# A change to a kernel

A Trainium2 kernel in Tile. Each change is traced through the code before it is run; then its result is given, and at the end why.

## The inputs

From the reference program:

~~~python
kernel_name = 'mk_decoder_postln_d2_seqx_r8_83b1b7'
~~~

The reference program's inputs, by name, type and shape:

~~~text
x: float32 [8, 128, 512]
ctx_4096: float32 [8, 128, 512]
L0_attn_Wq: float32 [512, 512]
L0_attn_bq: float32 [512]
L0_attn_Wk: float32 [512, 512]
L0_attn_bk: float32 [512]
L0_attn_Wv: float32 [512, 512]
L0_attn_bv: float32 [512]
L0_attn_Wo: float32 [512, 512]
L0_attn_bo: float32 [512]
L0_ffn_base_W: float32 [512, 512]
L0_ffn_gate_W: float32 [28, 512]
L0_ffn_lora_A: float32 [28, 8, 512]
L0_ffn_lora_B: float32 [28, 512, 8]
L1_attn_Wqkv: float32 [1536, 512]
L1_attn_q_ln_w: float32 [512]
L1_attn_q_ln_b: float32 [512]
L1_attn_k_ln_w: float32 [512]
L1_attn_k_ln_b: float32 [512]
L1_attn_Wout: float32 [512, 512]
L1_xattn_Wq: float32 [1536, 512]
L1_xattn_Wk: float32 [384, 512]
L1_xattn_Wv: float32 [384, 512]
L1_xattn_Wo: float32 [512, 1536]
L1_ffn_A: float32 [8, 16, 512]
L1_ffn_B: float32 [8, 512, 16]
L1_ffn_Wr: float32 [8, 512]
L1_ffn_br: float32 [8]
~~~

## The kernel

This version passes the check below. Parts that the changes do not touch are left out, as marked.

~~~python
import math
from contextlib import ExitStack
import numpy as np
import concourse.bass as bass
import concourse.tile as tile
from concourse import mybir
from concourse.masks import make_identity
from concourse._compat import with_exitstack
F32 = mybir.dt.float32
AF = mybir.ActivationFunctionType
ALU = mybir.AluOpType
AX = mybir.AxisListType
PSUM = bass.MemoryType.PSUM
P = 128
B, S, D = 8, 128, 512
NC = D // P
H, HD = 32, 16
E0, R0 = 28, 8
XH, KV, XD = 16, 4, 96
G = XH // KV
H1, R1 = 8, 16
TOPK = int(2 * math.log(S))
EPS = 1e-5
SCALE = 1.0 / math.sqrt(HD)
BIG = -1e30
C_CAUSAL, C_REL, C_HEAD = 0, P, 2 * P
N_MASK = 2 * P + 2
T_A, T_AS, T_IA, T_IB = 0, P, 2 * P, 3 * P
T_W, T_V, T_VS, T_JA, T_JB = 4 * P, 6 * P, 8 * P, 10 * P, 12 * P
N_DFT = 14 * P
def bc(ap, shape):
    return ap.to_broadcast(shape)
@with_exitstack
def decoder(ctx: ExitStack, tc: tile.TileContext, a: dict, out: bass.AP):
    nc = tc.nc
    glob = ctx.enter_context(tc.tile_pool(name="glob", bufs=1))
    xp = ctx.enter_context(tc.tile_pool(name="xp", bufs=10))
# ... lines 38 to 50 stand in the diff
        n = src.shape[1]
        nc.sync.dma_start(t[:, :n], src)
        return t
    def weight4(key):
        return weight(key).rearrange("p (c o) -> p c o", c=NC)
    ident = glob.tile([P, P], F32, tag="ident", name="ident")
    make_identity(nc, ident)
    neghalf = glob.tile([P, 1], F32, tag="neghalf", name="neghalf")
    nc.gpsimd.memset(neghalf, -0.5)
    masks = glob.tile([P, N_MASK], F32, tag="masks", name="masks")
    vecs = glob.tile([P, 2, NC], F32, tag="vecs", name="vecs")
    wf1 = glob.tile([P, NC * (H1 + H1 * R1) + D], F32, tag="wf1", name="wf1")
    br_bc = glob.tile([P, H1], F32, tag="br_bc", name="br_bc")
    causal = masks[:, C_CAUSAL : C_CAUSAL + P]
    rel = masks[:, C_REL : C_REL + P]
    pair = masks[:, C_HEAD : C_HEAD + 2]
    def mm_acc(ps, pairs):
        n = len(pairs)
        for i, (l, r) in enumerate(pairs):
            nc.tensor.matmul(ps, lhsT=l, rhs=r, start=(i == 0), stop=(i == n - 1))
    def normalize(dst, src, name):
        st = sm.tile([P, 6], F32, tag="bnst", name=f"st_{name}")
        nc.vector.bn_stats(st, src)
        mv = sm.tile([P, 2], F32, tag="bnmv", name=f"mv_{name}")
        nc.vector.bn_aggr(mv, st)
        ve = sm.tile([P, 1], F32, tag="ve", name=f"ve_{name}")
        nc.vector.tensor_scalar(ve, mv[:, 1:2], EPS, None, ALU.add)
        rs = sm.tile([P, 1], F32, tag="rs", name=f"rs_{name}")
        nc.gpsimd.tensor_tensor(rs, ve, neghalf, ALU.pow)
        nc.vector.tensor_scalar(dst, src, mv[:, 0:1], rs, ALU.subtract, ALU.mult)
    def add_norm(x_old, ps, name):
        r = xp.tile([P, D], F32, tag="x", name=f"x_{name}")
        nc.vector.tensor_tensor(r, ps, x_old, ALU.add)
        normalize(r, r, name)
        return r
    def transposed(src, n, width, dst, name, engines):
        for i0 in range(0, n, 4):
            k = min(4, n - i0)
            pt = bank(f"pt_{name}_{i0}")
            for i in range(k):
                nc.tensor.transpose(
                    pt[:width, i * P : (i + 1) * P],
                    src[:, (i0 + i) * width : (i0 + i + 1) * width],
                    ident,
                )
            o = dst[:, i0 : i0 + k, :]
            s = pt[:width, : k * P].rearrange("w (k t) -> w k t", k=k)
            if engines[(i0 // 4) % len(engines)] == "v":
                nc.vector.tensor_copy(o, s)
            else:
                nc.scalar.copy(o, s)
    def padded(v):
        return v[:, :, 0:3:2, :]
    class Heads16:
        def __init__(self, pool, units, bias, o_dst, name):
            self.pool, self.units, self.o_dst, self.name = pool, units, o_dst, name
            s = [banks(f"s_{name}_{i}") for i in range(2)]
            for u, (qT, kbd, _) in enumerate(units):
                for r in range(4):
                    rows = slice(32 * r, 32 * r + 32)
                    nc.tensor.matmul(
                        s[r // 2][:, r % 2, u * 256 : (u + 1) * 256],
                        lhsT=qT[rows, :], rhs=kbd[rows], start=True, stop=True,
                    )
            self.e = pool.tile([P, 16, P], F32, tag="e", name=f"e_{name}", bufs=2)
            self.m = sm.tile([P, 16], F32, tag="m", name=f"m_{name}")
            self.su = sm.tile([P, 16], F32, tag="su_a", name=f"su_{name}")
            for i in range(2):
                h = slice(8 * i, 8 * i + 8)
                bias(self.e[:, h, :], s[i], 2 * i)
                nc.vector.tensor_reduce(self.m[:, h], self.e[:, h, :], AX.X, ALU.max, negate=True)
        def exps(self, half):
            for i in range(8 * half, 8 * half + 8):
                nc.scalar.activation(
                    self.e[:, i, :], self.e[:, i, :], AF.Exp,
# ... lines 126 to 132 stand in the diff
            self.rb = self.pool.tile([P, 2, 8, HD], F32, tag="rb", name=f"rb_{self.name}", bufs=2)
            nc.gpsimd.tensor_copy(
                self.rb.rearrange("p u (r x) d -> p u r x d", r=4),
                bc(rc.rearrange("p (r u x) -> p u r x", r=4, u=2).unsqueeze(4), [P, 2, 4, 2, HD]),
            )
        def out(self):
            o = bank(f"o_{self.name}")
            for u, (_, _, v) in enumerate(self.units):
                for x in range(2):
                    for r in range(4):
                        nc.tensor.matmul(
                            o[32 * r : 32 * r + 32, u * P : (u + 1) * P],
                            lhsT=v[:, 48 * r + 16 * x : 48 * r + 16 * x + 32],
                            rhs=self.pT[:, 4 * r + 2 * u + x, :], start=(x == 0), stop=(x == 1),
                        )
            for u in range(2):
                nc.tensor.transpose(
                    o[:, (2 + u) * P : (3 + u) * P], self.rb[:, u].rearrange("p h d -> p (h d)"), ident
                )
            o4 = o.rearrange("p (x u q) -> p x u q", x=2, u=2)
# ... lines 153 to 198 stand in the diff
        late.extend(rest)
        while len(late) > lag:
# ... lines 201 to 212 stand in the diff
                return t, [lambda f=f: nc.sync.dma_start(t[:, f], a[key][:, f]) for f in range(NC)]
            def tokens(p):
                t = ap.tile([P, NC, 2 * P], F32, tag="xT", name=f"xT0_{p}")
                nc.sync.dma_start(t, a["xT"][:, p])
                return t
            nc.sync.dma_start(vecs, a["vecs"])
            wq, wq_parts = by_columns("L0_Wq")
            wk, wk_parts = by_columns("L0_Wk")
            wq_parts[0]()
            xts = [tokens(0)]
            wk_parts[0]()
            nc.sync.dma_start(masks, a["masks"])
            wv = weight4("L0_Wv")
# ... lines 226 to 229 left out
            xts.append(tokens(1))
            wo = weight4("L0_Wo")
            for b in range(B):
                xs[b] = xp.tile([P, D], F32, tag="x", name=f"x_in_{b}")
                nc.sync.dma_start(xs[b], a["x"][b])
            nc.sync.dma_start(dft, a["dft"])
            for b in range(B):
                ct = l0.tile([P, D], F32, tag=f"ct{b}", name=f"ct_{b}")
                nc.sync.dma_start(ct, a["ctx"][b])
                cts.append(ct)
# ... lines 240 to 243 left out
            nc.sync.dma_start(wf1, a["F1"])
            nc.sync.dma_start(br_bc, a["F1_br"].partition_broadcast(P))
            vs = []
            def new_values(p):
                v = ap.tile([P, 2, H // 2, 3, HD], F32, tag="v", name=f"v0_{p}")
                nc.gpsimd.memset(v[:, :, :, 1, :].rearrange("p j a d -> p (j a) d"), 0.0)
                vs.append(v)
            def values(p, j):
                pv = bank(f"pv0_{p}_{j}")
                mm_acc(pv, [(xts[p][:, c, j * P : (j + 1) * P], wv[:, c, :]) for c in range(NC)])
                by_head = lambda t: t.rearrange("p (a x d) -> p a x d", x=2, d=HD)
                nc.vector.tensor_tensor(padded(vs[p][:, j]), by_head(pv), by_head(bqkv[:, 0, :]), ALU.add)
            def queries_keys(p, f):
                pqk = bank(f"pqk0_{p}_{f}")
                mm_acc(pqk[:, : 2 * P], [(wq[:, f, c, :], xts[p][:, c, :]) for c in range(NC)])
                qT = ap.tile([P, 2 * P], F32, tag="qT", name=f"qT0_{p}_{f}")
                nc.scalar.activation(qT, pqk[:, : 2 * P], AF.Identity, bias=bq4[:, f : f + 1], scale=SCALE)
                mm_acc(pqk[:, 2 * P :], [(wk[:, f, c, :], xts[p][:, c, :]) for c in range(NC)])
                kbd = ap.tile([P, 2, 2 * P], F32, tag="kbd", name=f"kbd0_{p}_{f}")
# ... lines 263 to 275 left out
            def projection(b, oT):
                po = bank(f"po0_{b}")
                mm_acc(po, [(oT[:, b % 2, c, :], wo[:, c, :]) for c in range(NC)])
                nc.gpsimd.tensor_tensor(xs[b], xs[b], bqkv[:, 1, :], ALU.add)
                xs[b] = add_norm(xs[b], po, f"a0_{b}")
            nc.vector.tensor_scalar(bq4, vecs[:, 0, :], SCALE, None, ALU.mult)
            NP = B // 2
            steps = [(p, f) for p in range(NP) for f in range(NC)]
            oTs = []
            prev = None
            qk = queries_keys(0, 0)
            new_values(0)
            values(0, 0)
            for n, (p, f) in enumerate(steps):
                if f == 0:
                    oTs.append(ap.tile([P, 2, NC, P], F32, tag="oT", name=f"oT0_{p}"))
                qT, kbd = qk
                units = []
                for j in range(2):
                    toks = slice(j * P, (j + 1) * P)
                    v = vs[p][:, j].rearrange("p a x d -> p (a x d)")[:, f * 192 : (f + 1) * 192]
                    units.append((qT[:, toks], kbd[:, :, toks], v))
                now = Heads16(ap, units, causal_bias, oTs[p][:, :, f, :], f"a0_{p}_{f}")
                now.exps(0)
                if n + 1 < len(steps):
                    qk = queries_keys(*steps[n + 1])
                if prev:
                    prev.turn()
                now.exps(1)
                if f == 0:
                    values(p, 1)
                    if p + 2 < NP:
                        xts.append(tokens(p + 2))
                elif f == NC - 1:
                    if p + 1 < NP:
                        new_values(p + 1)
                        values(p + 1, 0)
                elif p:
                    projection(2 * p - 3 + f, oTs[p - 1])
                if prev:
                    prev.out()
                prev = now
            prev.turn()
            prev.out()
            for j in range(2):
                projection(B - 2 + j, oTs[NP - 1])
# ... lines 322 to 329 stand in the diff
                nc.tensor.matmul(pa, lhsT=dft[:, T_A : T_A + P], rhs=x, start=True, stop=True)
                xa = cp.tile([P, D], F32, tag="xa", name=f"xa_{b}")
                nc.scalar.copy(xa, pa)
                pb = banks(f"pb_{b}")
                for i, t0 in enumerate((T_A, T_AS)):
                    nc.tensor.matmul(pb[:, i, :], lhsT=dft[:, t0 : t0 + P], rhs=ct, start=True, stop=True)
                pr = cp.tile([P, 2, D], F32, tag="pr", name=f"pr_{b}")
                nc.vector.tensor_tensor(pr, pb, bc(xa.unsqueeze(1), [P, 2, D]), ALU.mult)
                pc = bank(f"pc_{b}")
                for i in range(NC):
                    cols = slice(i * P, (i + 1) * P)
                    mm_acc(pc[:, cols], [(pr[:, 0, cols], dft[:, T_IA : T_IA + P]), (pr[:, 1, cols], dft[:, T_IB : T_IB + P])])
                co = cp.tile([P, NC, P], F32, tag="co", name=f"co_{b}")
                nc.scalar.copy(co.rearrange("p c t -> p (c t)"), pc)
                top = sm.tile([P, NC, 8], F32, tag="top", name=f"top_{b}")
                nxt = sm.tile([P, NC, 8], F32, tag="nxt", name=f"nxt_{b}")
                wk1 = cp.tile([P, NC, P], F32, tag="wk1", name=f"wk1_{b}")
                wk2 = cp.tile([P, NC, P], F32, tag="wk2", name=f"wk2_{b}")
                for i in range(NC):
                    nc.vector.max(top[:, i, :], co[:, i, :])
                    nc.vector.match_replace(wk1[:, i, :], top[:, i, :], co[:, i, :], BIG)
                    nc.vector.max(nxt[:, i, :], wk1[:, i, :])
                nc.vector.memset(nxt[:, :, TOPK - 8 :], BIG)
                for i in range(NC):
                    nc.vector.match_replace(wk2[:, i, :], nxt[:, i, :], wk1[:, i, :], BIG)
                ex = cp.tile([P, NC, P], F32, tag="ex", name=f"ex_{b}", bufs=3)
                nc.gpsimd.tensor_tensor(ex, co, bc(top[:, :, 0:1], [P, NC, P]), ALU.subtract)
                nc.scalar.activation(ex, ex, AF.Exp)
                nc.vector.scalar_tensor_tensor(ex, wk2, BIG, ex, ALU.is_equal, ALU.mult)
                su = sm.tile([P, NC], F32, tag="su", name=f"su_{b}")
                nc.vector.tensor_reduce(su, ex, AX.X, ALU.add)
                rc = sm.tile([P, NC], F32, tag="rcw", name=f"rcw_{b}")
                nc.vector.reciprocal(rc, su)
                nc.gpsimd.tensor_tensor(ex, ex, bc(rc.unsqueeze(2), [P, NC, P]), ALU.mult)
                return ex
            def shifted_sum(b, ex):
                x, ct = xs[b], cts[b]
                wT = cp.tile([P, NC, P], F32, tag="wT", name=f"wT_{b}")
                transposed(ex.rearrange("p c t -> p (c t)"), NC, P, wT, f"wT_{b}", "a")
                pw = banks(f"pw_{b}")
# ... lines 370 to 374 left out
                wf = cp.tile([P, 2, D], F32, tag="wf", name=f"wf_{b}")
                nc.scalar.copy(wf, pw)
                terms = []
                for n, (t0, j0) in enumerate(((T_V, T_JA), (T_VS, T_JB))):
                    pv = banks(f"pvf_{b}_{n}")
                    for i in range(2):
                        nc.tensor.matmul(
                            pv[:, i, :], lhsT=dft[:, t0 + i * P : t0 + (i + 1) * P], rhs=ct, start=True, stop=True
                        )
                    vw = cp.tile([P, 2, D], F32, tag=f"vw{n}", name=f"vw_{b}_{n}")
                    nc.vector.tensor_tensor(vw, pv, wf, ALU.mult)
                    terms += [(dft[:, j0 + i * P : j0 + (i + 1) * P], vw[:, i, :]) for i in range(2)]
                po = bank(f"poc_{b}")
                mm_acc(po, terms)
                xs[b] = add_norm(x, po, f"c0_{b}")
            for b in range(B):
                ex = weights_of_shifts(b)
# ... lines 392 to 398 stand in the diff
        nc.gpsimd.tensor_scalar(alibi[:, h, :], rel, slope, None, ALU.mult)
    lnv = kp.tile([P, 4, D], F32, tag="lnv", name="lnv")
    nc.sync.dma_start(lnv, a["L1_ln"].partition_broadcast(P))
# ... lines 402 to 409 stand in the diff
            xT = fp.tile([P, NC, P], F32, tag="xT", name=f"xTf0_{b}")
            transposed(xs[b], NC, P, xT, f"xTf0_{b}", "a")
            pg = banks(f"pg_{b}")[:, 0, :]
            mm_acc(pg[:, :NG], [(xT[:, c, :], wga[:, c, :]) for c in range(NC)])
            lg = fp.tile([P, E0 + 6], F32, tag="lg", name=f"lg_{b}")
            nc.gpsimd.memset(lg[:, E0:], BIG)
            nc.scalar.copy(lg[:, :E0], pg[:, :E0])
            top = sm.tile([P, 8], F32, tag="topg", name=f"topg_{b}")
            nc.vector.max(top, lg)
            two = sm.tile([P, 8], F32, tag="two", name=f"two_{b}")
            nc.gpsimd.memset(two[:, 2:8], BIG)
            nc.vector.tensor_copy(two[:, 0:2], top[:, 0:2])
            lr = fp.tile([P, E0 + 6], F32, tag="lr", name=f"lr_{b}")
            nc.vector.match_replace(lr, two, lg, BIG)
            gx = fp.tile([P, E0], F32, tag="gx", name=f"gx_{b}")
            nc.vector.tensor_scalar(gx, lg[:, :E0], top[:, 0:1], None, ALU.subtract)
            nc.scalar.activation(gx, gx, AF.Exp)
            nc.vector.scalar_tensor_tensor(gx, lr[:, :E0], BIG, gx, ALU.is_equal, ALU.mult)
            su = sm.tile([P, 1], F32, tag="sug", name=f"sug_{b}")
            nc.vector.tensor_reduce(su, gx, AX.X, ALU.add)
            rc = sm.tile([P, 1], F32, tag="rcg", name=f"rcg_{b}")
            nc.vector.reciprocal(rc, su)
            nc.vector.tensor_scalar(gx, gx, rc, 16.0 / R0, ALU.mult, ALU.mult)
            hs = fp.tile([P, E0, R0], F32, tag="hs", name=f"hs_{b}")
            nc.vector.tensor_tensor(
                hs, pg[:, E0:NG].rearrange("p (e r) -> p e r", e=E0), bc(gx.unsqueeze(2), [P, E0, R0]), ALU.mult
            )
            return xT, hs
        def projection(b, xT, hs):
            hT = fp.tile([HG, 2, P], F32, tag="hT", name=f"hT_{b}")
            transposed(hs.rearrange("p e r -> p (e r)"), 2, HG, hT, f"hT_{b}", "a")
            po = bank(f"pof0_{b}")
            mm_acc(
                po,
                [(xT[:, c, :], wbase[:, c, :]) for c in range(NC)] + [(hT[:, j, :], wlb[:, j, :]) for j in range(2)],
            )
            xs[b] = add_norm(xs[b], po, f"f0_{b}")
        for b in range(B):
            r = routed(b)
# ... lines 449 to 456 stand in the diff
            return xT
        def queries_keys(b, xT):
            qk = []
            for i, (n, w) in enumerate((("q", w1q), ("k", w1k))):
                pq = bank(f"p{n}1_{b}")
                mm_acc(pq, [(xT[:, c, :], w[:, c, :]) for c in range(NC)])
                q = ap.tile([P, D], F32, tag=n, name=f"{n}1_{b}")
                nc.vector.tensor_scalar(q, pq, 8.0, -8.0, ALU.min, ALU.max)
                normalize(q, q, f"{n}1_{b}")
                nc.gpsimd.tensor_tensor(q, q, lnv[:, 2 * i, :], ALU.mult)
                nc.gpsimd.tensor_tensor(q, q, lnv[:, 2 * i + 1, :], ALU.add)
                qk.append(q)
            return qk
        def values(b, xT):
            pv = bank(f"pv1_{b}")
            mm_acc(pv, [(xT[:, c, :], w1v[:, c, :]) for c in range(NC)])
            v = ap.tile([P, H // 2, 3, HD], F32, tag="v", name=f"v1_{b}")
            nc.gpsimd.memset(v[:, :, 1, :], 0.0)
            nc.vector.tensor_scalar(padded(v), pv.rearrange("p (a x d) -> p a x d", x=2, d=HD), 8.0, -8.0, ALU.min, ALU.max)
            return v.rearrange("p a x d -> p (a x d)")
        def turned_both(b, q, k):
            qT = ap.tile([P, NC, P], F32, tag="qT", name=f"qT1_{b}")
            transposed(q, NC, P, qT, f"qT1_{b}", "a")
            pt = bank(f"pTk1_{b}")
            for c in range(NC):
                nc.tensor.transpose(pt[:, c * P : (c + 1) * P], k[:, c * P : (c + 1) * P], ident)
            kbd = ap.tile([P, 2, D], F32, tag="kbd", name=f"kbd1_{b}")
            nc.vector.tensor_tensor(kbd, bc(pt.unsqueeze(1), [P, 2, D]), bc(pair.unsqueeze(2), [P, 2, D]), ALU.mult)
            return qT, kbd
        def projection(b, oT):
            po = bank(f"po1_{b}")
            mm_acc(po, [(oT[:, c, :], w1o[:, c, :]) for c in range(NC)])
            xs[b] = add_norm(xs[b], po, f"a1_{b}")
        def alibi_bias(f):
            def bias(e, s, r0):
                heads = alibi[:, 8 * f : 8 * f + 16, :].rearrange("p (u r x) k -> p r u (x k)", u=2, r=4)
                nc.vector.tensor_tensor(
                    e.rearrange("p (r u x) k -> p r u (x k)", r=2, u=2),
                    s.rearrange("p r (u y) -> p r u y", u=2),
                    heads[:, r0 : r0 + 2],
                    ALU.add,
                )
            return bias
        xT = turned_tokens(0)
        qk = turned_both(0, *queries_keys(0, xT))
        v = values(0, xT)
        xT = turned_tokens(1)
        prev = oT_before = None
        for b in range(B):
            qT, kbd = qk
            v_now = v
            oT = ap.tile([P, NC, P], F32, tag="oT", name=f"oT1_{b}")
            for f in (0, 2):
                units = []
                for i in (f, f + 1):
                    feats = slice(i * P, (i + 1) * P)
                    units.append((qT[:, i, :], kbd[:, :, feats], v_now[:, i * 192 : (i + 1) * 192]))
                now = Heads16(ap, units, alibi_bias(f), oT[:, f : f + 2, :], f"a1_{b}_{f}")
                now.exps(0)
                if b + 1 < B:
                    if f == 0:
                        raw = queries_keys(b + 1, xT)
                    else:
                        qk = turned_both(b + 1, *raw)
                        v = values(b + 1, xT)
                if prev:
                    prev.turn()
                now.exps(1)
                if f == 2:
                    if b:
                        projection(b - 1, oT_before)
                    if b + 2 < B:
                        xT = turned_tokens(b + 2)
                if prev:
                    prev.out()
                prev = now
            oT_before = oT
        prev.turn()
        prev.out()
# ... lines 536 to 627 stand in the diff
                    for g in range(KV):
                        nc.tensor.matmul(
                            po[32 * g : 32 * g + 32, :],
# ... lines 631 to 640 stand in the diff
                po,
                [
                    (oT[:, i % NS, i // NS * P : (i // NS + 1) * P], wos[i // 4][:, i % 4, :])
                    for i in range(NX)
# ... lines 645 to 681 stand in the diff
            m = sm.tile([P, 1], F32, tag="m1", name=f"m1_{b}")
            nc.vector.tensor_reduce(m, lg, AX.X, ALU.max)
            nc.vector.tensor_scalar(lg, lg, m, None, ALU.subtract)
            nc.scalar.activation(lg, lg, AF.Exp)
            su = sm.tile([P, 1], F32, tag="su1", name=f"su1_{b}")
            nc.vector.tensor_reduce(su, lg, AX.X, ALU.add)
            rc = sm.tile([P, 1], F32, tag="rc1", name=f"rc1_{b}")
            nc.vector.reciprocal(rc, su)
            nc.vector.tensor_scalar(lg, lg, rc, H1 * 32.0 / R1, ALU.mult, ALU.mult)
            ls = fp.tile([P, H1, R1], F32, tag="ls", name=f"ls_{b}")
            nc.vector.tensor_tensor(
# ... lines 693 to 709 stand in the diff
    t[:, C_CAUSAL : C_CAUSAL + P] = np.where(k <= q, 0.0, BIG)
    t[:, C_REL : C_REL + P] = np.where(k <= q, k - q, -1e32)
    t[:, C_HEAD : C_HEAD + 2] = (np.arange(P)[:, None] // HD) % 2 == np.arange(2)
    return t
def _slots(n, chunk):
    f = np.concatenate([64 * chunk + np.arange(64)] * 2)
    cos = np.arange(P) < 64
    last = np.zeros(P, bool)
    if chunk == 0:
        f[64], cos[64], last[64] = n // 2, True, True
    return f, cos, last
def _analysis(n, chunk, length, swapped):
    f, cos, last = _slots(n, chunk)
    w = 2 * np.pi * ((np.arange(length)[:, None] * f) % n) / n
    t = np.where(cos != swapped, np.cos(w), np.sin(w))
    return np.where(last & swapped, 0.0, t)
def _synthesis(n, chunk, crossed, sign):
    f, cos, last = _slots(n, chunk)
    w = 2 * np.pi * ((f[:, None] * np.arange(P)) % n) / n
    c = np.where((f == 0) | last, 1.0, 2.0)[:, None] / n
    t = c * (np.sin(w) * np.where(cos, sign, -sign)[:, None] if crossed else np.cos(w))
    return np.where(last[:, None], 0.0, t) if crossed else t
def _dft_table():
# ... lines 733 to 737 left out
    for c in range(2):
        i = slice(c * P, (c + 1) * P)
# ... lines 740 to 749 left out
def _layouts(i):
    x, c = i["x"], i["ctx_4096"]
    xT = x.reshape(B // 2, 2 * P, NC, P).transpose(3, 0, 2, 1)
    cT = c.reshape(B // 2, 2 * S, NC, P).transpose(3, 0, 2, 1)
    wqkv = i["L1_attn_Wqkv"]
    cols = lambda v: v.reshape(NC, P).T
# ... lines 756 to 791 left out
    NS = XD // 32
# ... lines 793 to 813 left out
~~~

## The check

Each version is built for the chip and then run in the instruction-level simulator with its race detector on. The run must end, and the outputs must be finite and agree with the reference within bounds. A version can fail by a data race, a semaphore race, a deadlock, NaN or inf, wrong values, a read of memory that it has not written, or a refusal by the build. The simulator fills memory that was never written with NaN and refuses most reads of bytes that still belong to an earlier tile. Tile gives a tile its slot at its first write; tiles of one tag take their slots in the order in which the code first writes them, while other ready work may be reordered; a deadlock over slots is found when the kernel is built. The race detector takes semaphore waits and drains, with what follows from them, as order. Queue order serves between TensorE's matmuls and transposes, except in the row-tile case below; on another engine it does not order a compute instruction's write after an earlier compute instruction's read, whatever the distance. It also counts as data races, when nothing orders them, two engines on one PSUM bank and 32-partition quadrant, reads included; two matmuls from different row tiles of one tiling mode into one bank and quadrant; and two Pool instructions in which different Q7 cores both read or both write the same 16 partitions, the cores being counted from each operand's start partition. A wait on an engine's compute instruction covers its earlier compute instructions. Most reads of SBUF or PSUM bytes last written under another tensor's name are refused, padding included.

## Change 1, to the kernel above

~~~diff
--- before.py
+++ after.py
@@ -38,13 +38,13 @@
     wp = ctx.enter_context(tc.tile_pool(name="wp", bufs=8))
     sm = ctx.enter_context(tc.tile_pool(name="sm", bufs=4))
     ps1 = ctx.enter_context(tc.tile_pool(name="ps1", bufs=4, space=PSUM))
-    wide = []
-    def stage_banks(stage, **kw):
-        return tc.tile_pool(name=f"ps_{stage}", space=PSUM, reuse_waits="tile", **kw)
+    ps2 = ctx.enter_context(tc.tile_pool(name="ps2", bufs=2, space=PSUM))
+    def stage(name, bufs):
+        return tc.tile_pool(name=name, bufs=bufs, reuse_waits="tile")
     def bank(name):
         return ps1.tile([P, 512], F32, tag="ps1", name=name)
     def banks(name):
-        return wide[-1].tile([P, 2, 512], F32, tag="ps2", name=name)
+        return ps2.tile([P, 2, 512], F32, tag="ps2", name=name)
     def weight(key):
         src = a[key]
         t = wp.tile([P, 2048], F32, tag="w", name=f"w_{key}")
@@ -126,7 +126,7 @@
                     bias=self.m[:, i : i + 1], accum_out=self.su[:, i : i + 1],
                 )
         def turn(self):
-            self.pT = self.pool.tile([P, 16, P], F32, tag="pT", name=f"pT_{self.name}", bufs=2)
+            self.pT = self.pool.tile([P, 16, P], F32, tag="pT", name=f"pT_{self.name}", bufs=1)
             transposed(self.e.rearrange("p h k -> p (h k)"), 16, P, self.pT, self.name, "va")
             rc = sm.tile([P, 16], F32, tag="rc", name=f"rc_{self.name}")
             nc.vector.reciprocal(rc, self.su)
@@ -153,46 +153,6 @@
             rT = self.pool.tile([P, 2, P], F32, tag="rT", name=f"rT_{self.name}")
             nc.scalar.copy(rT, o4[:, 1])
             nc.vector.tensor_tensor(self.o_dst, o4[:, 0], rT, ALU.mult)
-    def heads16(pool, units, bias, o_dst, name, flip):
-        s = wide[-1].tile([P, 4, 512], F32, tag="s4", name=f"s_{name}")
-        for u, (qT, kbd, _) in enumerate(units):
-            for r in range(4):
-                rows = slice(32 * r, 32 * r + 32)
-                nc.tensor.matmul(
-                    s[:, r, u * 256 : (u + 1) * 256], lhsT=qT[rows, :], rhs=kbd[rows], start=True, stop=True
-                )
-        e = pool.tile([P, 16, P], F32, tag="e", name=f"e_{name}", bufs=2)
-        m = sm.tile([P, 16], F32, tag="m", name=f"m_{name}")
-        su = sm.tile([P, 16], F32, tag="su_a", name=f"su_{name}")
-        rc = sm.tile([P, 16], F32, tag="rc", name=f"rc_{name}")
-        for r0 in (0, 2):
-            h = slice(4 * r0, 4 * r0 + 8)
-            bias(e[:, h, :], s[:, r0 : r0 + 2, :], r0)
-            nc.vector.tensor_reduce(m[:, h], e[:, h, :], AX.X, ALU.max, negate=True)
-        for r0 in (0, 2):
-            h = slice(4 * r0, 4 * r0 + 8)
-            for i in range(4 * r0, 4 * r0 + 8):
-                nc.scalar.activation(
-                    e[:, i, :], e[:, i, :], AF.Exp, bias=m[:, i : i + 1], accum_out=su[:, i : i + 1]
-                )
-            nc.vector.reciprocal(rc[:, h], su[:, h])
-            nc.gpsimd.tensor_tensor(e[:, h, :], e[:, h, :], bc(rc[:, h].unsqueeze(2), [P, 8, P]), ALU.mult)
-        def rest():
-            pT = pool.tile([P, 16, P], F32, tag="pT", name=f"pT_{name}", bufs=2)
-            transposed(e.rearrange("p h k -> p (h k)"), 16, P, pT, name, "avvv" if flip else "vavv")
-            o = bank(f"o_{name}")
-            for u, (_, _, v) in enumerate(units):
-                for r in range(4):
-                    i = 4 * r + 2 * u
-                    nc.tensor.matmul(
-                        o[32 * r : 32 * r + 32, u * 256 : (u + 1) * 256],
-                        lhsT=v[:, 32 * r : 32 * r + 32], rhs=pT[:, i : i + 2, :], start=True, stop=True,
-                    )
-            o4 = o.rearrange("p (u x q) -> p u x q", u=2, x=2)
-            oe = pool.tile([P, 2, P], F32, tag="oe", name=f"oe_{name}")
-            nc.scalar.mul(oe, o4[:, :, 0, :], pair[:, 0:1])
-            nc.vector.scalar_tensor_tensor(o_dst, o4[:, :, 1, :], pair[:, 1:2], oe, ALU.mult, ALU.add)
-        return rest
     xs = [None] * B
     late = []
     def later(*rest, lag=2):
@@ -201,12 +161,11 @@
             late.pop(0)()
     def flush():
         later(lag=0)
-    with tc.tile_pool(name="l0", bufs=1) as l0:
+    with stage("l0", 1) as l0:
         bqkv = l0.tile([P, 2, D], F32, tag="bqkv", name="bqkv")
         dft = l0.tile([P, N_DFT], F32, tag="dft", name="dft")
         cts = []
-        with tc.tile_pool(name="a0", bufs=2) as ap, stage_banks("a0", bufs=2) as psw:
-            wide.append(psw)
+        with stage("a0", 2) as ap:
             bq4 = ap.tile([P, NC], F32, tag="bq4", name="bq4", bufs=1)
             def by_columns(key):
                 t = wp.tile([P, NC, NC, P], F32, tag="w", name=f"w_{key}")
@@ -322,8 +281,7 @@
         w1v = weight4("L1_Wv")
         w1o = weight4("L1_Wo")
         xw = {k: weight(f"X_{k}") for k in ("k", "v")}
-        with tc.tile_pool(name="c0", bufs=2) as cp, stage_banks("c0", bufs=2) as psw:
-            wide.append(psw)
+        with stage("c0", 2) as cp:
             def weights_of_shifts(b):
                 x, ct = xs[b], cts[b]
                 pa = bank(f"pa_{b}")
@@ -392,7 +350,7 @@
                 later(lambda b=b, ex=ex: shifted_sum(b, ex), lag=1)
             flush()
     a1k = ctx.enter_context(ExitStack())
-    kp = a1k.enter_context(tc.tile_pool(name="a1k", bufs=1))
+    kp = a1k.enter_context(stage("a1k", 1))
     alibi = kp.tile([P, H, P], F32, tag="alibi", name="alibi")
     for h in range(H):
         slope = float(np.float32(1.0) / np.power(np.float32(2.0), np.float32((h + 1) * 8.0 / H)))
@@ -402,8 +360,7 @@
     nc.gpsimd.tensor_scalar(lnv[:, 0:2, :], lnv[:, 0:2, :], SCALE, None, ALU.mult)
     NG = E0 + E0 * R0
     HG = E0 * R0 // 2
-    with tc.tile_pool(name="f0", bufs=4) as fp, stage_banks("f0", bufs=2) as psw:
-        wide.append(psw)
+    with stage("f0", 4) as fp:
         wga = wlora[:, : NC * NG].rearrange("p (c o) -> p c o", c=NC)
         wlb = wlora[:HG, NC * NG : NC * NG + 2 * D].rearrange("p (j o) -> p j o", j=2)
         def routed(b):
@@ -449,8 +406,7 @@
             later(lambda b=b, r=r: projection(b, *r), lag=1)
         flush()
     xw |= {k: weight(f"X_{k}") for k in ("q0", "q1")}
-    with tc.tile_pool(name="a1", bufs=2) as ap, stage_banks("a1", bufs=2) as psw:
-        wide.append(psw)
+    with stage("a1", 2) as ap:
         def turned_tokens(b):
             xT = ap.tile([P, NC, P], F32, tag="xT", name=f"xTa1_{b}")
             transposed(xs[b], NC, P, xT, f"xTa1_{b}", "a")
@@ -536,92 +492,107 @@
         projection(B - 1, oT)
     a1k.close()
     xw |= {k: weight(f"X_{k}") for k in ("q2", "o0", "o1", "o2")}
-    with tc.tile_pool(name="x1", bufs=2) as ap, stage_banks("x1", bufs=1) as psw:
-        wide.append(psw)
+    with stage("x1", 2) as ap, stage("f1", 2) as fp:
         NS = XD // 32
         NX = G * NS
         wqs = [xw[f"q{i}"].rearrange("p (c o) -> p c o", c=NC) for i in range(3)]
         wk = xw["k"][:, : NC * KV * XD].rearrange("p (c o) -> p c o", c=NC)
         wv = xw["v"][:, : NC * KV * XD].rearrange("p (c o) -> p c o", c=NC)
         wos = [xw[f"o{i}"].rearrange("p (c o) -> p c o", c=4) for i in range(3)]
-        def sources_values(pr):
-            src = [
-                ap.tile([P, NC, 2 * P], F32, tag="cT", name=f"cT_{pr}"),
-                ap.tile([P, NC, 2 * P], F32, tag="xT", name=f"xTx1_{pr}"),
-            ]
-            nc.sync.dma_start(src[0], a["ctxT"][:, pr])
-            for j in range(2):
-                transposed(xs[2 * pr + j], NC, P, src[1][:, :, j * P : (j + 1) * P], f"xTx1_{pr}_{j}", "a")
-            v = ap.tile([P, 2, 2, KV * XD], F32, tag="v", name=f"vx_{pr}")
-            for j in range(2):
-                for s in range(2):
-                    pv = bank(f"pvx_{pr}_{j}_{s}")
-                    mm_acc(pv[:, : KV * XD], [(src[s][:, c, j * P : (j + 1) * P], wv[:, c, :]) for c in range(NC)])
-                    nc.vector.tensor_copy(v[:, j, s, :], pv[:, : KV * XD])
-            kT = ap.tile([P, NS, 2, 2 * P], F32, tag="kT", name=f"kTx_{pr}")
-            for n in range(NS):
-                pk = bank(f"pkx_{pr}_{n}")
-                for s in range(2):
+        NL = H1 + H1 * R1
+        wra = wf1[:, : NC * NL].rearrange("p (c o) -> p c o", c=NC)
+        wb = wf1[:, NC * NL :]
+        class Front:
+            def __init__(self, pr):
+                self.pr = pr
+                self.cT = ap.tile([P, NC, 2 * P], F32, tag="cT", name=f"cT_{pr}", bufs=1)
+                nc.sync.dma_start(self.cT, a["ctxT"][:, pr])
+                self.v = ap.tile([P, 2, 2, KV * XD], F32, tag="v", name=f"vx_{pr}")
+                self.kT = ap.tile([P, NS, 2, 2 * P], F32, tag="kT", name=f"kTx_{pr}")
+                self.qT = ap.tile([P, NX, 2 * P], F32, tag="qT", name=f"qTx_{pr}")
+                self.xT = ap.tile([P, NC, 2 * P], F32, tag="xT", name=f"xTx1_{pr}", bufs=1)
+                self.pieces = [lambda s=s, j=j: self.values(s, j) for s in range(2) for j in range(2)]
+                self.pieces += [lambda n=n: self.keys(n) for n in range(NS)]
+                self.pieces += [lambda i=i: self.queries(i) for i in range(0, NX, 2)]
+            def values(self, s, j):
+                toks = slice(j * P, (j + 1) * P)
+                if s == 1:
+                    transposed(xs[2 * self.pr + j], NC, P, self.xT[:, :, toks], f"xTx1_{self.pr}_{j}", "a")
+                src = self.xT if s else self.cT
+                pv = bank(f"pvx_{self.pr}_{j}_{s}")
+                mm_acc(pv[:, : KV * XD], [(src[:, c, toks], wv[:, c, :]) for c in range(NC)])
+                nc.vector.tensor_copy(self.v[:, j, s, :], pv[:, : KV * XD])
+            def keys(self, n):
+                pk = bank(f"pkx_{self.pr}_{n}")
+                for s, src in enumerate((self.cT, self.xT)):
                     mm_acc(
                         pk[:, s * 2 * P : (s + 1) * 2 * P],
-                        [(wk[:, c, n * P : (n + 1) * P], src[s][:, c, :]) for c in range(NC)],
+                        [(wk[:, c, n * P : (n + 1) * P], src[:, c, :]) for c in range(NC)],
                     )
-                nc.vector.tensor_copy(kT[:, n], pk.rearrange("p (s t) -> p s t", s=2))
-            qT = ap.tile([P, NX, 2 * P], F32, tag="qT", name=f"qTx_{pr}")
-            return src, v, kT, qT
-        def queries(pr, src, qT, i0, n):
-            for i in range(i0, i0 + n, 2):
-                pq = bank(f"pqx_{pr}_{i}")
+                nc.vector.tensor_copy(self.kT[:, n], pk.rearrange("p (s t) -> p s t", s=2))
+            def queries(self, i):
+                pq = bank(f"pqx_{self.pr}_{i}")
                 for d in range(2):
                     w = wqs[(i + d) // 4]
                     cols = slice((i + d) % 4 * P, ((i + d) % 4 + 1) * P)
-                    mm_acc(pq[:, d * 2 * P : (d + 1) * 2 * P], [(w[:, c, cols], src[1][:, c, :]) for c in range(NC)])
-                nc.scalar.copy(qT[:, i : i + 2, :], pq.rearrange("p (d t) -> p d t", d=2))
-        def heads8x(qT, kT, pT, h0, name, flip):
-            sc = wide[-1].tile([P, KV, 512], F32, tag="s4", name=f"s_{name}")
-            for u in range(2):
-                for n in range(NS):
-                    for g in range(KV):
-                        rows = slice(32 * g, 32 * g + 32)
-                        nc.tensor.matmul(
-                            sc[:, g, u * 256 : (u + 1) * 256],
-                            lhsT=qT[rows, (h0 + u) * NS + n, :], rhs=kT[rows, n], start=(n == 0), stop=(n == NS - 1),
-                        )
-            s8 = sc.rearrange("p g (u k) -> p (g u) k", u=2)
-            m = sm.tile([P, 8], F32, tag="mx", name=f"m_{name}")
-            su = sm.tile([P, 8], F32, tag="sux", name=f"su_{name}")
-            rc = sm.tile([P, 8], F32, tag="rcx", name=f"rc_{name}")
-            e = ap.tile([P, 8, 2 * P], F32, tag="e", name=f"e_{name}", bufs=2)
-            for i0 in (0, 4):
-                nc.vector.tensor_reduce(m[:, i0 : i0 + 4], s8[:, i0 : i0 + 4, :], AX.X, ALU.max, negate=True)
-            nc.vector.tensor_scalar(m, m, 1.0 / math.sqrt(XD), None, ALU.mult)
-            for i0 in (0, 4):
-                for i in range(i0, i0 + 4):
+                    mm_acc(pq[:, d * 2 * P : (d + 1) * 2 * P], [(w[:, c, cols], self.xT[:, c, :]) for c in range(NC)])
+                nc.scalar.copy(self.qT[:, i : i + 2, :], pq.rearrange("p (d t) -> p d t", d=2))
+            def go(self, n):
+                for _ in range(min(n, len(self.pieces))):
+                    self.pieces.pop(0)()
+        class Heads8:
+            def __init__(self, qT, kT, pT, su, h0, name):
+                self.pT, self.su, self.h0, self.name = pT, su, h0, name
+                sc = [banks(f"s_{name}_{i}") for i in range(2)]
+                for u in range(2):
+                    for n in range(NS):
+                        for g in range(KV):
+                            rows = slice(32 * g, 32 * g + 32)
+                            nc.tensor.matmul(
+                                sc[g // 2][:, g % 2, u * 256 : (u + 1) * 256],
+                                lhsT=qT[rows, (h0 + u) * NS + n, :], rhs=kT[rows, n], start=(n == 0), stop=(n == NS - 1),
+                            )
+                self.s = [t.rearrange("p g (u k) -> p (g u) k", u=2) for t in sc]
+                self.m = sm.tile([P, 8], F32, tag="mx", name=f"m_{name}")
+                for i in range(2):
+                    nc.vector.tensor_reduce(self.m[:, 4 * i : 4 * i + 4], self.s[i], AX.X, ALU.max, negate=True)
+                nc.vector.tensor_scalar(self.m, self.m, 1.0 / math.sqrt(XD), None, ALU.mult)
+                self.e = ap.tile([P, 8, 2 * P], F32, tag="e", name=f"e_{name}")
+            def exps(self, half):
+                for i in range(4):
+                    j = 4 * half + i
                     nc.scalar.activation(
-                        e[:, i, :], s8[:, i, :], AF.Exp,
-                        bias=m[:, i : i + 1], scale=1.0 / math.sqrt(XD), accum_out=su[:, i : i + 1],
+                        self.e[:, j, :], self.s[half][:, i, :], AF.Exp,
+                        bias=self.m[:, j : j + 1], scale=1.0 / math.sqrt(XD), accum_out=self.su[:, j : j + 1],
                     )
-                nc.vector.reciprocal(rc[:, i0 : i0 + 4], su[:, i0 : i0 + 4])
-                nc.gpsimd.tensor_tensor(
-                    e[:, i0 : i0 + 4, :], e[:, i0 : i0 + 4, :], bc(rc[:, i0 : i0 + 4].unsqueeze(2), [P, 4, 2 * P]), ALU.mult
-                )
-            def rest():
+            def turn(self):
                 for g in range(KV):
-                    pt = bank(f"pt_{name}_{g}")
+                    pt = bank(f"pt_{self.name}_{g}")
                     for s in range(2):
                         for u in range(2):
                             i = 2 * s + u
                             nc.tensor.transpose(
-                                pt[:, i * P : (i + 1) * P], e[:, 2 * g + u, s * P : (s + 1) * P], ident
+                                pt[:, i * P : (i + 1) * P], self.e[:, 2 * g + u, s * P : (s + 1) * P], ident
                             )
-                    o = pT[:, :, g, h0 : h0 + 2, :].rearrange("p s u t -> p s (u t)")
+                    o = self.pT[:, :, g, self.h0 : self.h0 + 2, :].rearrange("p s u t -> p s (u t)")
                     i = pt.rearrange("p (s x) -> p s x", s=2)
-                    if g % 2 == flip:
+                    if g % 2 == 0:
                         nc.vector.tensor_copy(o, i)
                     else:
                         nc.scalar.copy(o, i)
-            return rest
-        def mixed(b, v, pT, oT):
+        def mixed(b, v, pT, su, oT):
+            rc = sm.tile([P, 2, KV, 2], F32, tag="rcx", name=f"rcx_{b}")
+            nc.vector.reciprocal(rc.rearrange("p x g u -> p (x g u)"), su.rearrange("p x i -> p (x i)"))
+            rb = ap.tile([P, G, KV, 32], F32, tag="rb", name=f"rbx_{b}", bufs=1)
+            nc.gpsimd.tensor_copy(
+                rb.rearrange("p (x u) g d -> p x u g d", x=2),
+                bc(rc.rearrange("p x g u -> p x u g").unsqueeze(4), [P, 2, 2, KV, 32]),
+            )
+            pr = bank(f"prx_{b}")
+            for h in range(G):
+                nc.tensor.transpose(pr[:, h * P : (h + 1) * P], rb[:, h].rearrange("p g d -> p (g d)"), ident)
+            rT = ap.tile([P, 512], F32, tag="rT", name=f"rTx_{b}", bufs=1)
+            nc.scalar.copy(rT, pr)
             for n in range(NS):
                 po = bank(f"o_x1_{b}_{n}")
                 for s in range(2):
@@ -631,10 +602,7 @@
                             lhsT=v[:, s, g * XD + 32 * n : g * XD + 32 * n + 32],
                             rhs=pT[:, s, g].rearrange("p h t -> p (h t)"), start=(s == 0), stop=(s == 1),
                         )
-                if n == 1:
-                    nc.scalar.copy(oT[:, n, :], po)
-                else:
-                    nc.vector.tensor_copy(oT[:, n, :], po)
+                nc.vector.tensor_tensor(oT[:, n, :], po, rT, ALU.mult)
         def projection(b, oT):
             po = bank(f"pox_{b}")
             mm_acc(
@@ -645,37 +613,10 @@
                 ],
             )
             xs[b] = add_norm(xs[b], po, f"x1_{b}")
-        NP = B // 2
-        ready = sources_values(0)
-        queries(0, ready[0], ready[3], 0, NX)
-        for pr in range(NP):
-            src, v, kT, qT = ready
-            for j in range(2):
-                b = 2 * pr + j
-                toks = slice(j * P, (j + 1) * P)
-                pT = ap.tile([P, 2, KV, G, P], F32, tag="pT", name=f"pT_x1_{b}", bufs=1)
-                for h0 in (0, 2):
-                    later(heads8x(qT[:, :, toks], kT[:, :, :, toks], pT, h0, f"x1_{b}_{h0}", h0 // 2), lag=1)
-                    if pr + 1 < NP:
-                        if (j, h0) == (0, 2):
-                            ready = sources_values(pr + 1)
-                        elif j == 1:
-                            queries(pr + 1, ready[0], ready[3], h0 // 2 * 6, 6)
-                def rest(b=b, v=v[:, j], pT=pT):
-                    oT = ap.tile([P, NS, 512], F32, tag="oT", name=f"oTx_{b}")
-                    mixed(b, v, pT, oT)
-                    projection(b, oT)
-                later(rest, lag=1)
-        flush()
-    NL = H1 + H1 * R1
-    with tc.tile_pool(name="f1", bufs=4) as fp, stage_banks("f1", bufs=2) as psw:
-        wide.append(psw)
-        wra = wf1[:, : NC * NL].rearrange("p (c o) -> p c o", c=NC)
-        wb = wf1[:, NC * NL :]
         def scored(b):
             xT = fp.tile([P, NC, P], F32, tag="xT", name=f"xTf1_{b}")
             transposed(xs[b], NC, P, xT, f"xTf1_{b}", "a")
-            pl = banks(f"pl_{b}")[:, 0, :]
+            pl = bank(f"pl_{b}")
             mm_acc(pl[:, :NL], [(xT[:, c, :], wra[:, c, :]) for c in range(NC)])
             lg = sm.tile([P, H1], F32, tag="lg1", name=f"lg1_{b}")
             nc.vector.tensor_tensor(lg, pl[:, :H1], br_bc, ALU.add)
@@ -693,17 +634,63 @@
                 ls, pl[:, H1:NL].rearrange("p (h r) -> p h r", h=H1), bc(lg.unsqueeze(2), [P, H1, R1]), ALU.mult
             )
             return ls
-        def projection(b, ls):
+        def last(b, ls):
             lT = fp.tile([P, 1, P], F32, tag="lT", name=f"lT_{b}")
             transposed(ls.rearrange("p h r -> p (h r)"), 1, P, lT, f"lT_{b}", "a")
             po = bank(f"pof1_{b}")
             nc.tensor.matmul(po, lhsT=lT[:, 0, :], rhs=wb, start=True, stop=True)
             y = add_norm(xs[b], po, f"f1_{b}")
             nc.sync.dma_start(out[b], y)
+        front = Front(0)
+        front.go(13)
+        nxt = prev = None
+        done = []
+        low = []
+        def low_rank():
+            if done:
+                b = done.pop(0)
+                ls = scored(b)
+                if low:
+                    low.pop(0)()
+                low.append(lambda: last(b, ls))
+        mix = None
         for b in range(B):
-            ls = scored(b)
-            later(lambda b=b, ls=ls: projection(b, ls), lag=1)
-        flush()
+            pr, j = divmod(b, 2)
+            if j == 0:
+                if nxt:
+                    front = nxt
+                nxt = Front(pr + 1) if 2 * pr + 2 < B else None
+            toks = slice(j * P, (j + 1) * P)
+            pT = ap.tile([P, 2, KV, G, P], F32, tag="pT", name=f"pT_x1_{b}", bufs=1)
+            su = sm.tile([P, 2, 8], F32, tag="sux", name=f"su_x1_{b}")
+            for hh in range(2):
+                now = Heads8(front.qT[:, :, toks], front.kT[:, :, :, toks], pT, su[:, hh], 2 * hh, f"x1_{b}_{hh}")
+                now.exps(0)
+                if nxt:
+                    nxt.go(2)
+                else:
+                    low_rank()
+                if prev:
+                    prev.turn()
+                now.exps(1)
+                if nxt:
+                    nxt.go(2 if (j, hh) == (0, 0) else 1)
+                else:
+                    low_rank()
+                if mix and hh == 0:
+                    mix()
+                prev = now
+            def mix(b=b, v=front.v[:, j], pT=pT, su=su):
+                oT = ap.tile([P, NS, 512], F32, tag="oT", name=f"oTx_{b}", bufs=1)
+                mixed(b, v, pT, su, oT)
+                projection(b, oT)
+                done.append(b)
+        prev.turn()
+        low_rank()
+        mix()
+        while done:
+            low_rank()
+        low.pop(0)()
 def _mask_table():
     q, k = np.arange(P)[:, None], np.arange(P)[None, :]
     t = np.zeros((P, N_MASK), np.float32)
~~~

### Trace

1. Hunks in order.
 - Hunk 1 replaces the per-stage PSUM pools with one global `ps2`, `bufs=2` of `[P, 2, 512]`. `stage(name, bufs)` now makes SBUF pools with `reuse_waits="tile"`.
 - Hunk 2 takes `pT` in `Heads16` from two slots to one.
 - Hunk 3 deletes `heads16`.
 - Hunks 4 to 8 open the pools of l0, a0, c0, a1k, f0 and a1 through `stage` and drop their `stage_banks` pools.
 - Hunk 9 opens x1 and f1 together and replaces `sources_values`, `queries` and `heads8x` with `Front` and `Heads8`. It moves the softmax division into `mixed`, through `rb`, `prx` and `rT`.
 - Hunk 10 uses `rT` in the `oT` write.
 - Hunks 11 and 12 write the new main loop and use `bank` for `pl`.

2. PSUM space. `ps1` has 4 slots of 512 fp32, one 2 KiB bank each. `ps2` has 2 slots of two banks. 4 + 4 = 8 banks, which is exactly what a partition has. No other PSUM pool is left in the printed lines, since each `stage_banks` is removed.

3. SBUF in the joint x1/f1 stage, bytes per partition.
 - x1: cT 4096, v 2·6144, kT 2·6144, qT 2·12288, xT 4096, e 2·8192, pT 16384, rb 2048, rT 2048, oT 6144. Sum 100352.
 - f1: two each of xT 2048, ls 512 and lT 512, sum 6144.
 - `wp` 65536 and `xp` 20480. `glob` is about 5.9 KB, and `sm` about 4.2 KB.
 - The total is near 202600 against about 212992 usable, a margin of about 10 KB. Some allocations may stand in left-out lines, but the visible sum does not exceed the space.

4. Is `pT` with one slot in `Heads16` a cycle? In a trip `prev.turn()` writes pT(n-1) and `prev.out()` of the same trip reads it. The next first write of the tag is the following trip's `prev.turn()`. All readers come earlier in the code, so it only costs overlap.

5. Score banks. `Heads16` takes two `ps2` tiles and `bias` drains both within the constructor. `Heads8` takes two, drained by `exps(0)` and `exps(1)`, both written before the next `Heads8`. In the trip nothing else takes `ps2`, because `scored` now uses `bank`. Row tiles: g = 0, 1 share tile sc[0] but lie in different banks (`g % 2` picks a 512-column half), so two row groups never meet in one bank. That is what the Trainium skill's PSUM page asks for under bank collisions.

6. Pieces of `Front`. NS = 3, NX = 12, so 4 values + 3 keys + 6 queries = 13. `front.go(13)` empties Front(0). In a pair the trips call 2+2, 2+1, 2+1, 2+1 = 13, so Front(pr+1) is finished before it becomes `front`. Count agrees.

7. Values order. The comprehension `for s in range(2) for j in range(2)` gives (0,0), (0,1), (1,0), (1,1). Hence in trip (j, hh) = (0, 0) the first `nxt.go(2)` runs both s = 0 pieces and the second runs both s = 1 pieces: all four value pieces in that one trip.

8. Single-slot `cT` and `xT`. Front(1).cT is written by DMA at b=0, after all readers of Front(0).cT in `go(13)`. Front(2) starts at b=2, after Front(1)'s thirteen pieces. `xT` likewise. These close by code order.

9. `qT` and `kT`, two slots. Front(2)'s first writes of them are in later trips of b=2 and after. Front(0)'s last reader is `Heads8` for b=1, hh=1, written earlier. Closed.

10. `v`, two slots, by the same test. Front(0).v takes slot A, Front(1).v slot B (first written at b=0). Front(2).v needs slot A. Who reads Front(0).v last? `def mix(b=b, v=front.v[:, j], ...)` made at the end of b=1 binds Front(0).v[:, 1]. That `mix` is called in b=2, hh=0, by `if mix and hh == 0: mix()`. In that same trip the order is: `Heads8`, `exps(0)`, `nxt.go(2)`, `prev.turn()`, `exps(1)`, `nxt.go(2)`, `mix()`. So the first write of Front(2).v comes before the last reader of the tile whose slot it needs. Can the scheduler get past it by running `mix` first?

11. Follow b=2, hh=0 over the four `ps1` slots.
 - `values(0, 0)`: `pvx_2_0_0` gets a bank and its matmuls run. `nc.vector.tensor_copy(self.v[:, j, s, :], ...)` is the first write of Front(2).v and waits for slot A. The bank stays held.
 - `values(0, 1)`: `pvx_2_1_0` takes a second bank and its copy waits likewise.
 - `prev.turn()`: four `pt` tiles pass through the two remaining banks; their copies go to pT(1), whose slot is already held, and free the banks.
 - `values(1, 0)`: the transpose bank is copied to `xT` by ScalarE and freed; `pvx_2_0_1` then holds a third bank.
 - `values(1, 1)`: its transpose bank uses the fourth and frees it; `pvx_2_1_1` holds the fourth.
 All four slots now belong to `pvx` tiles whose only reader is a copy into Front(2).v.

12. `mix()` for b=1 then asks for `pr = bank(f"prx_{b}")` and afterwards for `po = bank(f"o_x1_{b}_{n}")`. Tiles of one tag are first written in code order, so `prx_1` comes after `pvx_2_1_1` and cannot take a bank before it. No slot frees until a `pvx` copy runs. That copy needs slot A, slot A needs the release of Front(0).v, and the release needs the `po` matmuls of `mixed(1)`, which need banks behind `prx_1`. The ring is closed, and other ready work cannot break it, since no member is ready.

13. Could the release come sooner? `v` is one tile per pair holding both j, and a release depends on all accessors of the tile, so mix(0) at b=1 is not enough. Is `reuse_waits="tile"` a way out? Its meaning is not printed, but no way of waiting on reuse lets new bytes replace v before the `po` matmuls have read them.

14. Trip b=0 shows why it does not strike sooner: Front(1).v has a free slot B, and `mix` is None. Only from b=2 does the third tile meet it.

15. Remaining places. `mixed` reads `rc` as (x g u), matching `su[:, hh]` with index 2g+u; `rb` becomes (x u) g d and `prx` puts partition 32g+d for head 2x+u, which matches `po` rows 32g and columns h·P. All of `rb`, 32·4 = 128 columns for each of the four h, is written before the transpose. `pT` of the next b is first written by `turn` in hh=1, after `mix`. `oT`, `rb` and `rT`, one slot each, have their readers in the same `mix`. `low_rank` consumes 0 to 7 in order, and the final `low.pop(0)()` emits the last.

16. Weighing. Values and spaces look sound. The cycle of steps 10 to 12, between the `ps1` slots and slot A of `v`, holds on every schedule, because code order within tags fixes it. The forecast is that the build reports a deadlock over slots in the x1 stage at b=2, before any simulation.

Verdict before the run: it deadlocks (chance of passing: 5 in 100).

### Result

The version deadlocked.

~~~text
DeadlockException: Deadlock detected!
Tile cT_3_6224 (needed by I-6225, InstDMACopy from kernel.py::509) is waiting for a slot of tag 'cT' of pool 'x1' (bufs=1); all of that tag's slots are held by cT_2_5704.
Tile vx_2_5706 (needed by I-5752, InstTensorCopy from kernel.py::524) is waiting for a slot of tag 'v' of pool 'x1' (bufs=2); all of that tag's slots are held by vx_0_5144, vx_1_5276.
Tile prx_1_5816 (needed by I-5817, InstMatmult from kernel.py::593) is waiting for a slot of tag 'ps1' of pool 'ps1' (bufs=4); all of that tag's slots are held by pvx_2_0_0_5747, pvx_2_0_1_5793, pvx_2_1_0_5753, pvx_2_1_1_5805.
Tile rbx_2_6068 (needed by I-6069, InstTensorCopy from kernel.py::587) is waiting for a slot of tag 'rb' of pool 'x1' (bufs=1); all of that tag's slots are held by rbx_1_5814.
Tile s_x1_3_1_0_6131 (needed by I-6133, InstMatmult from kernel.py::551) is waiting for a slot of tag 'ps2' of pool 'ps2' (bufs=2); all of that tag's slots are held by s_x1_3_0_0_5972, s_x1_3_0_1_5973.
Tile e_x1_3_0_6002 (needed by I-6003, InstActivation from kernel.py::564) is waiting for a slot of tag 'e' of pool 'x1' (bufs=2); all of that tag's slots are held by e_x1_2_0_5742, e_x1_2_1_5907.
If the tiles on a line above must be live at the same time, raise bufs= for their tag or give some of them another tag.
  line 797, in kernel: with tile.TileContext(nc) as tc:
~~~

## Trying a fix

Steps 10 to 12 found this fault: vx_2 waits for a slot of 'v' held by vx_0 and vx_1, while prx_1 waits behind four pvx_2 tiles in 'ps1'. The lines for cT_3, rbx_2, s_x1_3_1_0 and e_x1_3_0 are later work queued behind that ring.

~~~diff
--- before.py
+++ after.py
@@ -667,10 +667,12 @@
                 now = Heads8(front.qT[:, :, toks], front.kT[:, :, :, toks], pT, su[:, hh], 2 * hh, f"x1_{b}_{hh}")
                 now.exps(0)
+                if prev:
+                    prev.turn()
+                if mix and hh == 0:
+                    mix()
                 if nxt:
                     nxt.go(2)
                 else:
                     low_rank()
-                if prev:
-                    prev.turn()
                 now.exps(1)
                 if nxt:
@@ -678,6 +680,4 @@
                 else:
                     low_rank()
-                if mix and hh == 0:
-                    mix()
                 prev = now
             def mix(b=b, v=front.v[:, j], pT=pT, su=su):
~~~

`prev.turn()` completes pT(1), then `mix()` reads Front(0).v, and only then `nxt.go(2)` first writes Front(2).v, so every reader precedes the reuse. The same holds at b=4. No tile or byte is added, the thirteen pieces keep their count, and `low_rank` still finds its tokens in order. Of PSUM, mixing needs only `ps1` banks, whose earlier readers all precede it. What remains is a numerical or race fault that the deadlock hid. Chance of passing: 86 in 100.

The patched version passed the check.

The run confirms that calling `mix()` ahead of `nxt.go(2)` removes the deadlock and that no other fault showed; the patched version was not run on a chip. The patch cures the fault. It gives up code order that put pieces of the next `Front`, or `low_rank()`, ahead of `prev.turn()`, also at hh=1, where `v` did not need it. A third slot for `v`, at 6144 bytes, is another place; it was not tried.

## Why change 1 failed

The check's text gives one half of the rule: tiles of one tag are first written in code order. The messages show the other: a tile waits while earlier tiles hold all slots of its tag, and `vx_0` holds its slot until its last reader has run. The four copies into `vx_2` wait for that slot and hold all four `ps1` banks, and that reader comes after `prx_1`, which needs one of them. With two slots of `v`, placing that reader in the code before those copies keeps the ring from closing. Before the change, `later(..., lag=1)` ran the `rest` of b-1 at h0=0, before `sources_values(pr + 1)` at h0=2.

On a chip. The build stops while the instructions are being ordered, so no program exists and nothing reaches a chip.

The trace in hindsight. The forecast of a deadlock was right, and steps 10 to 12 decided it. The recounts agree: 100352 and 6144 bytes, 13 pieces as 4+3+3+3, eight PSUM banks. Step 3 leaned on left-out allocations; the patched version allocates the same tiles and passes, so the space suffices. Step 13 leaned on the unprinted meaning of `reuse_waits="tile"`; the deadlock shows that it opens no way out of this ring.

To carry over. When work for the next group is interleaved ahead of the last reader of an older group, count the slots of the tag it fills and the PSUM banks its waiting copies hold. If those copies hold every bank and that reader needs one first written later in code order, the ring closes.
